# A change to a kernel

A Trainium2 kernel in raw Bass. Each change is traced through the code before it is run; then its result is given, and at the end why.

## The inputs

From the reference program:

~~~python
kernel_name = 'mk_adaln_ffn_d1_seqx_r4_1af548'
~~~

The reference program's inputs, by name, type and shape:

~~~text
x: float32 [64, 64, 256]
cond_1024: float32 [64, 256]
L0_cond_gate_w: float32 [768, 4]
L0_cond_gate_b: float32 [4]
L0_cond_time_w: float32 [256, 8]
L0_cond_time_b: float32 [8]
L0_cond_ew1: float32 [4, 256, 1024]
L0_cond_eb1: float32 [4, 1024]
L0_cond_ew2: float32 [4, 1024, 256]
L0_cond_eb2: float32 [4, 256]
L0_cond_sw1: float32 [256, 1024]
L0_cond_sb1: float32 [1024]
L0_cond_sw2: float32 [1024, 256]
L0_cond_sb2: float32 [256]
L0_ffn_index_b: int32 [512]
L0_ffn_index_t: int32 [512]
L0_ffn_sw1: float32 [128, 256]
L0_ffn_sb1: float32 [128]
L0_ffn_sw2: float32 [128, 256]
L0_ffn_sb2: float32 [128]
L0_ffn_sw3: float32 [256, 128]
L0_ffn_sb3: float32 [256]
L0_ffn_s_ln_g: float32 [128]
L0_ffn_s_ln_b: float32 [128]
L0_ffn_sg_w: float32 [1, 256]
L0_ffn_sg_b: float32 [1]
L0_ffn_eg_w: float32 [8, 256]
L0_ffn_eg_b: float32 [8]
L0_ffn_exp_bias: float32 [8]
L0_ffn_ew1: float32 [8, 128, 256]
L0_ffn_eb1: float32 [8, 128]
L0_ffn_ew2: float32 [8, 128, 256]
L0_ffn_eb2: float32 [8, 128]
L0_ffn_ew3: float32 [8, 256, 128]
L0_ffn_eb3: float32 [8, 256]
L0_ffn_sel_ln_g: float32 [128]
L0_ffn_sel_ln_b: float32 [128]
~~~

## The kernel

This version passes the check below. Parts that the changes do not touch are left out, as marked.

~~~python
from contextlib import ExitStack, contextmanager
import concourse.bass as bass
from concourse import mybir
F32 = mybir.dt.float32
F16 = mybir.dt.float16
I32 = mybir.dt.int32
ACT = mybir.ActivationFunctionType
ALU = mybir.AluOpType
AX = mybir.AxisListType
P = 128
NB, NT, D = 64, 64, 256
TOK = NB * NT
H = 1024
E, SH = 4, 4
DB, HB = D // P, H // P
HEAD = NT // 3
HP = HEAD + (NT - 2 * HEAD)
WS = 1024.0
# ... lines 19 to 31 left out
NSLOT = -(-(NR * SLOTS + sum(LEAD)) // 4) * 4
# ... lines 33 to 36 left out
XC = TOK + SEG + 2
WE = 8192
FE, FH, M = 8, 128, 512
MG = M // P
EPS = 1e-5
ROUND = 12582912.0
NJ = FE + 1
# ... lines 44 to 49 left out
FC = 512
NQ = TOK // FC
NH = 2 * NQ
# ... lines 53 to 56 left out
def program(nc, a):
    with ExitStack() as ctx:
        def sb(name, shape, dt=F32):
            return ctx.enter_context(nc.sbuf_tensor(name, shape, dt))
        def sem(name):
            return ctx.enter_context(nc.semaphore(name))
        W = sb("W", [P, (E + 1) * WE], F16)
        X = sb("X", [P, 2 * DB, XC], F16)
        acc = sb("acc", [P, DB, COLS])
        hbuf = sb("hbuf", [P, 2, 2, HB, CH], F16)
        h32 = sb("h32", [P, 4, 2 * CH])
        xs = sb("xs", [P, 2, 2 * DB, CH], F16)
        ytmp = sb("ytmp", [P, 2, DB, CH])
        ident = sb("ident", [P, P])
        onesm = sb("onesm", [P, P])
        tri = sb("tri", [P, P])
        stage = sb("stage", [P, 2, 1024])
        F0 = sb("F0", [P, 1024], F16)
        V0 = sb("V0", [P, 2, D], F16)
        w3e = sb("w3e", [P, FE, D])
# ... lines 77 to 79 left out
        vals = sb("vals", [P, MG, 4], F16)
# ... lines 81 to 86 left out
        fb1 = sb("fb1", [P, NJ])
        fb2 = sb("fb2", [P, NJ])
        gam = sb("gam", [P, 2])
# ... lines 90 to 98 left out
        xtok = X[:, :, 1:1 + TOK].rearrange("p k (b t) -> p k b t", t=NT)
# ... lines 100 to 110 left out
        oh16 = prep[:, MX:MX + MG * MX // 2].bitcast(F16).rearrange("p (g s) -> p g s", g=MG)
# ... lines 112 to 122 left out
        w30, vg, ce8w = f0w[:, 0:D], f0w[:, D:2 * D], f0w[0:FE, D:2 * D]
        late = [acc[:, 1, q * CB * BS:(q + 1) * CB * BS] for q in range(12, 15)]
        b3e, betrep, mean0, b3s = late[0][0:FE, 0:D], late[1][:, 0:P], late[1][:, P:2 * P], late[2][:, 0:D]
# ... lines 126 to 129 left out
        betm = xsw[:, 4 * NSLOT:4 * NSLOT + 2 * FE * FE].bitcast(F32).rearrange("p (e f) -> p e f", f=FE)
        yw = ytmp[:, :, :, :].rearrange("p a b c -> p (a b c)")
        lhs = yw[:, 0:260].bitcast(F16).rearrange("p (u k c) -> p u k c", u=2, k=2)
# ... lines 133 to 136 left out
        ps1 = [ctx.enter_context(nc.psum_tensor(f"ps_hidden{j}", [P, 512], F32)) for j in range(4)]
        psy2 = ctx.enter_context(nc.psum_tensor("ps_out", [P, 2, 512], F32))
        psy = [psy2[:, j, :] for j in range(2)]
        psg = ctx.enter_context(nc.psum_tensor("ps_small", [P, 512], F32))
        pst = ctx.enter_context(nc.psum_tensor("ps_turn", [P, 512], F32))
        zeros = hbuf[:, 0, 0, 0:2, :].rearrange("p h c -> p (h c)")
        def w1(e, part, db, hb):
            return W[:, bass.ds(e * WE + (part * 2048 + db * 1024 + hb * P), P)]
        def w2(e, part, hb, db):
            return W[:, bass.ds(e * WE + (4096 + part * 2048 + hb * D + db * P), P)]
        def fw(part, which, db):
            at = (part * 2 + which) * 2 * P + db * P
# ... lines 149 to 246 left out
        SW = W32[:, 0:E * WE // 2]
        def take(base, lo, shape, dt=F32):
            n = 1
            for s in shape:
                n *= s
            words = n if dt is not F16 else n // 2
            v = base[:, lo:lo + words]
            if dt is not F32:
                v = v.bitcast(dt)
            names = "abc"[:len(shape)]
            if len(shape) == 1:
                return v
            return v.rearrange(f"p ({' '.join(names)}) -> p {' '.join(names)}",
                               **{c: s for c, s in zip(names, shape)})
        GC = NJ * P
        CR, GR = 3, 6
        chl = take(SW, 0, [CR, 2 * DB, FC], F16)
        ghl = take(SW, 3072, [GR, 2, FC], F16)
        s32 = take(SW, 6144, [2, FC])
        g32 = take(SW, 7168, [2, FC])
        sq = take(SW, 8192, [2, FC])
# ... lines 268 to 273 stand in the diff
        gcg32 = take(hw, 2 * GC, [GC])
        sqg = h32[:, :, :].rearrange("p a b -> p (a b)")[:, 0:GC]
        xw = X[:, :, :].bitcast(F32)
        moe, moe2, xg = yw[:, 0:D], yw[:, D:2 * D], yw[:, 2 * D:3 * D]
        ce8 = yw[0:FE, 3 * D:4 * D]
        stf = stage[:, :, :].rearrange("p a b -> p (a b)")
        ctab = stf[0:1, 0:MX].bitcast(I32)
        rwr = take(stf, 640, [DB, 9])
        rb = stf[:, 668:677]
        eb = stf[:, 680:688]
        io8 = stf[:, 690:698]
        fb2s = stf[:, 700:701]
        rlg = stf[:, 712:721]
        rsg = stf[:, 724:733]
        rsel = stf[:, 736:744]
        rcand = stf[:, 748:756]
        roh = stf[:, 760:768]
        rm = stf[:, 772:782]
        rse = stf[:, 790:798]
        rstdg = stf[:, 800:800 + NJ]
        tmg = stf[:, 812:812 + NJ]
        rstd = stf[:, 836:836 + NQ * MG]
        tms = stf[:, 868:868 + 2 * MG]
        qms = stf[:, 876:876 + 2 * MG]
        sums2 = stf[:, 884:884 + NQ * MG]
# ... lines 299 to 304 stand in the diff
        misc_in, w3s_in, ce8_in, xg_in = sem("misc_in"), sem("w3s_in"), sem("ce8_in"), sem("xg_in")
        x_rows_in = [sem(f"x_rows_in{q}") for q in range(NQ)]
        const2_ready = sem("const2_ready")
        c_hi, c_lo = sem("c_hi"), sem("c_lo")
        s_ready, g_made, g_hi, g_ready = sem("s_ready"), sem("g_made"), sem("g_hi"), sem("g_ready")
        c_done, sq_ready = sem("c_done"), sem("sq_ready")
# ... lines 311 to 316 stand in the diff
        score_ready, diff_ready, mix_ready = sem("score_ready"), sem("diff_ready"), sem("mix_ready")
        hot2_ready, hot_turned, hot_taken, pick_mm = (sem("hot2_ready"), sem("hot_turned"), sem("hot_taken"),
                                                      sem("pick_mm"))
# ... lines 320 to 326 stand in the diff
        def product(which, j):
            n = (j + 1) // 2
            c = (j - SETS[n][0] + which * 2) * P
            return ps1[2 + n % 2][:, c:c + P]
        def centre_bank(n):
            return (ps1[3][:, :], ps1[2][:, :], psy[0][:, 0:P])[n]
        def last_bank(j):
            bank = (ps1[3][:, :], ps1[2][:, :], psy[0], pst[:, :], psg[:, :])[j // 2]
            return bank[:, j % 2 * D:(j % 2 + 1) * D]
        def row_bank(k, n):
            pair = (ps1[0], ps1[1]) if k in (5, 7) else (pst, psg)
            return pair[n // 2][:, n % 2 * D:(n % 2 + 1) * D]
        def fwg(j, which, db):
# ... lines 340 to 343 left out
        def halves(k, part):
            return chl[:, k % CR, part * DB:(part + 1) * DB, :].rearrange("p d (b t) -> p d b t", t=NT)
# ... lines 346 to 354 left out
        def stage2_loads(sp):
            def rows_in(j):
                s = (NPIECE + j) % 2
                if j < 2:
                    sp.wait_ge(r_split, NPIECE - 1 + j)
                else:
                    sp.wait_ge(xc_out[s], 16 * (j // 2))
                sp.dma_start(stage[:, s, :].rearrange("p (n d) -> p n d", d=D),
                             a["xR"][j * FC:(j + 1) * FC, :].rearrange("(n p) d -> p n d", p=P)) \
                    .then_inc(xc_in[s], 16)
            def rows_out(j):
                s = (NPIECE + j) % 2
                sp.wait_ge(xc_made, j + 1)
                sp.dma_start(a["xc"][j], stage[:, s, :]).then_inc(xc_out[s], 16)
            rows_in(0)
            for j in range(1, NQ):
                rows_in(j)
                rows_out(j - 1)
            rows_out(NQ - 1)
            for s in range(2):
                sp.wait_ge(xc_out[s], 16 * (NQ // 2))
            sp.wait_ge(key_ready, 1)
            sp.dma_start(a["keys"].rearrange("(g p) -> p g", p=P), f4[:, 8, :],
                         allow_slow_non_contiguous=True).then_inc(key_out, 16)
            sp.wait_ge(key_out, 16)
            sp.dma_start(keyrow, a["keys"].partition_broadcast(P)).then_inc(key_in, 16)
            sp.wait_ge(rows_ready, 1)
            sp.dma_start(a["gcols"].rearrange("(g p) -> p g", p=P), gcol,
                         allow_slow_non_contiguous=True).then_inc(gcol_out, 16)
            sp.wait_ge(gcol_out, 16)
            sp.dma_start(ctab, a["gcols"].unsqueeze(0)).then_inc(misc_in, 16)
            for dst, src in ((rwr, a["rw"]), (rb, a["rb"].partition_broadcast(P)),
                             (eb, a["eb"].partition_broadcast(P))):
                sp.dma_start(dst, src).then_inc(misc_in, 16)
            sp.wait_ge(ce8_out, 16)
            sp.wait_ge(summed_all, 1)
            for k in range(NQ):
                if k == NQ - 1:
                    sp.wait_ge(late_done, 2)
                sp.dma_start(xw[:, :, k * D:(k + 1) * D],
                             a["xc"][k].rearrange("p (n d) -> p n d", d=D)).then_inc(x_rows_in[k], 16)
                if k == 1:
                    sp.dma_start(fwr, a["fw"]).then_inc(fwr_in, 16)
                    sp.dma_start(w3s, a["w3t"][:, 0:D]).then_inc(w3s_in, 16)
                    sp.dma_start(ce8, a["ce8"]).then_inc(ce8_in, 16)
            out = a["out"].rearrange("(k n p) d -> p k n d", p=P, n=MG)
            for k in range(NQ):
                for h in range(2):
# ... lines 403 to 408 stand in the diff
                if k == NQ - 1:
                    act.wait_ge(late_done, 2)
                if k >= CR:
                    act.wait_ge(ab_done[1], k - CR + 1)
                nc.scalar.activation(halves(k, 0), summed(k), ACT.Copy).then_inc(c_hi, 1)
            def silu(k):
                act.wait_ge(ab_done[0], k + 1)
                if k >= 2:
                    act.wait_ge(g_made, k - 1)
                nc.scalar.activation(s32[:, k % 2, :], ps1[0][:, :], ACT.Silu,
                                     bias=fb1[:, 0:1], scale=1.0 / WS).then_inc(s_ready, 1)
            def square(k):
                act.wait_ge(c_done, k + 1)
                for n in range(MG):
                    i = nc.scalar.activation(sq[:, k % 2, n * P:(n + 1) * P], psy[k % 2][:, n * P:(n + 1) * P],
                                             ACT.Square, accum_out=sums2[:, k * MG + n:k * MG + n + 1])
                i.then_inc(sq_ready, 1)
            def g_high(k):
# ... lines 427 to 429 left out
                nc.scalar.activation(ghl[:, k % GR, 0, :], g32[:, k % 2, :], ACT.Copy,
                                     scale=1.0 / WS).then_inc(g_hi, 1)
            def gsilu(g, n):
                act.wait_ge(gab_done, g * 5 + (n + 1))
                for j in range(SETS[n][0], SETS[n][0] + SETS[n][1]):
                    i = nc.scalar.activation(sg[:, j * P:(j + 1) * P], product(0, j), ACT.Silu,
                                             bias=fb1[:, j:j + 1])
                i.then_inc(gs_ready, 1)
            def score(g):
                act.wait_ge(logit_ready, g + 1)
                nc.scalar.activation(rsg, rlg, ACT.Sigmoid).then_inc(score_ready, 1)
            def mix(g):
                act.wait_ge(diff_ready, g + 1)
# ... lines 443 to 452 stand in the diff
                act.wait_ge(sq_ready, 2 * q + 6)
                two = slice((2 * q + 4) * MG, (2 * q + 6) * MG)
                nc.scalar.activation(roots2[:, two], sums2[:, two], ACT.Sqrt, bias=epss,
                                     scale=WS * WS / FH).then_inc(root_made, 1)
            def groot(g):
                act.wait_ge(gvar_taken, g + 1)
                nc.scalar.activation(tmg, tmg, ACT.Sqrt).then_inc(groot_made, 1)
            act.wait_ge(misc_in, 4 * 16)
            cols = [act.alloc_register(f"act_column{j}") for j in range(16)]
            act.wait_ge(summed_all, 1)
            c_high(0)
            c_high(1)
            for at in range(P - ACOLS, P, 16):
                act.load(cols, ctab[0:1, at:at + 16])
                for j, x in enumerate(cols):
                    col = act.snap(x, min_val=0, max_val=COLS - 1)
                    i = nc.scalar.activation(cgT[:, :, at + j:at + j + 1], column(col), ACT.Copy)
            i.then_inc(cg_act, 1)
            for k in range(NQ):
                silu(k)
                if k + 2 < NQ:
# ... lines 474 to 483 left out
                    gsilu(0, 3)
                if k == 7:
                    mix(0)
                    gsilu(0, 4)
            root(0)
            square(NQ - 1)
            gcentre(0, 0)
            gcentre(0, 1)
            root(1)
            gcentre(0, 2)
            groot(0)
            def group(g):
                for n in range(5):
# ... lines 497 to 502 stand in the diff
            groups_of(act, group)
        def stage2_pe(pe, output_late):
            pe.wait_ge(const2_ready, 1)
            def first(k):
                pe.wait_ge(c_hi, k + 1)
                for which in range(2):
                    if k >= 1:
                        pe.wait_ge((s_ready, g_made)[which], k)
                    n = 0
                    for xp, wp in ((0, 0), (0, 1), (1, 0)):
                        if which == 0 and xp == 1:
                            pe.wait_ge(c_lo, k + 1)
                        for db in range(DB):
                            mm = pe.matmul(ps1[which][:, :], fw(wp, which, db), chl[:, k % CR, 2 * xp + db, :],
                                           start=(n == 0), stop=(n == 5))
                            n += 1
                    mm.then_inc(ab_done[which], 1)
            def centre(k):
# ... lines 521 to 525 left out
                for n in range(MG):
                    for part in range(2):
                        mm = pe.matmul(psy[k % 2][:, n * P:(n + 1) * P], ghl[:, k % GR, part, n * P:(n + 1) * P], Cm,
                                       start=(part == 0), stop=(part == 1))
                mm.then_inc(c_done, 1)
            def second(k):
                if k >= 6:
                    pe.wait_ge(row_done, 2 * (k - 1))
                elif k == 5:
                    pe.wait_ge(g_made, NQ)
                elif k >= 1:
                    pe.wait_ge(row_done, 2 * k)
                for n in range(MG):
                    for i, (gp, vp) in enumerate(((0, 0), (0, 1), (1, 0))):
                        mm = pe.matmul(row_bank(k, n), ghl[:, k % GR, gp, n * P:(n + 1) * P], V0[:, vp, :],
                                       start=(i == 0), stop=(i == 2))
                mm.then_inc(u_done, 1)
            def router(g):
                pe.wait_ge(cg_pool, g + 1)
                pe.wait_ge(cg_act, 1)
                for db in range(DB):
                    pe.matmul(ps1[2][:, P:P + 9], cgT[:, db, :], rwr[:, db, :],
                              start=(db == 0), stop=(db == DB - 1))
            def gfirst(g, s):
                if s >= 2:
                    pe.wait_ge(gg_made, g * 5 + (s - 1))
                for j in range(SETS[s][0], SETS[s][0] + SETS[s][1]):
                    for which in range(2):
                        for db in range(DB):
                            mm = pe.matmul(product(which, j), fwg(j, which, db), cgT[:, db, :],
                                           start=(db == 0), stop=(db == DB - 1))
                mm.then_inc(gab_done, 1)
            def turn_hot(g):
                pe.wait_ge(hot2_ready, g + 1)
                pe.wait_ge(gg_made, g * 5 + 4)
                pe.transpose(ps1[3][0:FE, 0:P], roh, ident[:, :]).then_inc(hot_turned, 1)
            def gcentre(g, n):
                pe.wait_ge(gg_made, g * 5 + (4, 5, 5)[n])
                if n == 0:
                    pe.wait_ge(hot_taken, g + 1)
                if n == 2:
                    pe.wait_ge(sq_ready, NQ)
                j0, m = PARTS[n]
                pe.matmul(centre_bank(n), Cm32, gg[:, j0 * P:(j0 + m) * P], start=True,
                          stop=True).then_inc(gcen_done, 1)
            def gvariance(g):
                pe.wait_ge(gsq_ready, g * 3 + 3)
                for j in range(NJ):
                    mm = pe.matmul(psy[0][:, D + j:D + j + 1], sqg[:, j * P:(j + 1) * P], onesm[:, 0:1],
                                   start=True, stop=True)
                mm.then_inc(gvar_mm, 1)
# ... lines 577 to 594 stand in the diff
                first(k)
                if k == 6:
                    pe.wait_ge(fwr_in, 16)
                    router(0)
                    gfirst(0, 0)
                    gfirst(0, 1)
                centre(k - 1)
                if k >= 4:
                    second(k - 4)
                if k == 6:
# ... lines 605 to 612 stand in the diff
            for n in range(3):
                gcentre(0, n)
            pe.wait_ge(w3s_in, 16)
            pe.wait_ge(ce8_in, 16)
            pick(0)
            second(6)
            second(7)
            gvariance(0)
            gsecond(0)
            def group(g):
                pe.wait_ge(moe_ready, g)
                router(g)
                for s in range(5):
                    gfirst(g, s)
                turn_hot(g)
# ... lines 628 to 631 left out
                gsecond(g)
            groups_of(pe, group)
        def stage2_dve(dve, link, late_store):
            def c_low(k):
                dve.wait_ge(c_hi, k + 1)
                if k == NQ - 1:
                    dve.wait_ge(late_done, 2)
                nc.vector.tensor_tensor(halves(k, 1), summed(k), halves(k, 0), ALU.subtract).then_inc(c_lo, 1)
            def gated(k):
# ... lines 641 to 644 left out
                nc.vector.scalar_tensor_tensor(g32[:, k % 2, :], ps1[1][:, :], fb2s[:, 0:1], s32[:, k % 2, :],
# ... lines 646 to 654 left out
            def rows(k):
# ... lines 656 to 659 left out
                for n in range(MG):
# ... lines 661 to 663 left out
                    if n % 2 == 1:
                        i.then_inc(row_done, 1)
# ... lines 666 to 670 left out
            def glinks(g):
                def glink(i):
                    count[0] += 1
                    i.then_inc(gstep, 1)
                    dve.wait_ge(gstep, g * total[0] + count[0])
                return glink
            def logits(g):
                dve.wait_ge(gs_ready, g * 5 + 1)
                nc.vector.tensor_tensor(rlg, ps1[2][:, P:P + 9], rb, ALU.add).then_inc(logit_ready, 1)
# ... lines 680 to 685 left out
                                                       sg[:, j * P:(j + 1) * P], ALU.add, ALU.mult)
                i.then_inc(gg_made, 1)
            def choose(g):
                glink = glinks(g)
                dve.wait_ge(score_ready, g + 1)
                glink(nc.vector.tensor_tensor(rsel, rsg[:, 1:9], eb, ALU.add))
                glink(nc.vector.tensor_reduce(rm[:, 0:1], rsel, AX.X, ALU.max))
                glink(nc.vector.scalar_tensor_tensor(rcand, rsel, rm[:, 0:1], io8, ALU.is_equal, ALU.mult))
                glink(nc.vector.tensor_reduce(rm[:, 1:2], rcand, AX.X, ALU.min))
                nc.vector.tensor_scalar(roh, io8, rm[:, 1:2], None, ALU.is_equal).then_inc(hot2_ready, 1)
                dve.wait_ge(hot2_ready, g + 1)
                glink(nc.vector.tensor_tensor(rcand, roh, rsg[:, 1:9], ALU.mult))
                glink(nc.vector.tensor_reduce(rm[:, 5:6], rcand, AX.X, ALU.add))
# ... lines 699 to 705 stand in the diff
                glink(nc.vector.tensor_scalar(rm[:, 3:4], rm[:, 6:7], 0.5, 0.5, ALU.mult, ALU.add))
                glink(nc.vector.tensor_scalar(rm[:, 4:5], rm[:, 6:7], -0.5, 0.5, ALU.mult, ALU.add))
                dve.wait_ge(xg_in, g * 16 + 16)
                glink(nc.vector.scalar_tensor_tensor(moe, c0b, rm[:, 3:4], xg, ALU.mult, ALU.add))
                glink(nc.vector.tensor_scalar(rse, roh, rm[:, 4:5], None, ALU.mult))
            def groots_in(g):
                dve.wait_ge(gvar_mm, g + 1)
                nc.vector.tensor_scalar(tmg, psy[0][:, D:D + NJ], 1.0 / FH, EPS, ALU.mult,
                                        ALU.add).then_inc(gvar_taken, 1)
            def groots(g):
                glink = glinks(g)
# ... lines 717 to 746 stand in the diff
            c_low(1)
            late_store(0)
            begin()
            for k in range(NQ):
                gated(k)
                if k + 2 < NQ:
                    c_low(k + 2)
                if k == 6:
                    ggated(0, 0)
                g_low(k)
                if k == 0:
                    late_store(1)
                if k == 4:
                    rows(0)
                if k == 5:
                    rows(1)
                if k == 6:
                    ggated(0, 1)
                    rows(2)
# ... lines 766 to 779 stand in the diff
            groots_in(0)
            groots(0)
            mixed(0)
            end()
            def group(g):
                begin()
                for n in range(5):
                    ggated(g, n)
                choose(g)
# ... lines 789 to 794 stand in the diff
            groups_of(dve, group)
        def stage2_pool(pool, link):
            pool.wait_ge(rows_ready, 1)
            link(nc.gpsimd.tensor_scalar(Cm32, ident[:, :], -1.0 / FH, None, ALU.add))
            link(nc.gpsimd.tensor_copy(Cm, Cm32))
            nc.gpsimd.memset(epss, EPS * WS * WS)
            nc.gpsimd.iota(io8, pattern=[[1, FE]], base=-FE, channel_multiplier=0,
                           allow_small_or_imprecise_dtypes=True).then_inc(const2_ready, 1)
            regs = [pool.alloc_register(f"pool_column{j}") for j in range(48)]
            groups = pool.value_load(tab[0:1, NR * ROW + 2:NR * ROW + 3], min_val=1, max_val=MGX)
            def addresses(g, at, j):
                pool.load(regs[j:j + 16], ctab[0:1, g * P + at:g * P + at + 16])
                return [pool.snap(x, min_val=0, max_val=COLS - 1) for x in regs[j:j + 16]]
# ... lines 808 to 820 left out
            def roots(q):
# ... lines 822 to 829 left out
                link(nc.gpsimd.tensor_scalar(tms, sums2[:, two], 1.0 / FH, EPS, ALU.mult, ALU.add))
# ... lines 831 to 837 left out
            def scatter(g):
                pool.wait_ge(moe_ready, g + 1)
                nc.gpsimd.indirect_dma_start(
                    out=a["out"], out_offset=bass.IndirectOffsetOnAxis(ap=sid[:, g:g + 1], axis=0),
                    in_=moe, in_offset=None, bounds_check=TOK - 1, oob_is_err=False).then_inc(scat_done, 16)
# ... lines 843 to 870 left out
        def _(sp):
            for n, (dram, place, *_) in enumerate(opening):
                sp.dma_start(place, dram).then_inc(start_in[n], 16)
                if n == 1:
                    for dst, src in ((b1[:, :], a["b1"]), (b2[:, :], a["b2"])):
                        sp.dma_start(dst, src).then_inc(first_in, 16)
            for q in range(1, 8):
                sp.dma_start(x32[:, :, q * 512:(q + 1) * 512],
                             a["xT"][:, :, q * 512:(q + 1) * 512]).then_inc(x_in[q], 16)
            for dst, src in ((gw, a["gate_w"].rearrange("(k p) e -> p k e", p=P)),
                             (tw, a["time_w"].rearrange("(k p) e -> p k e", p=P)),
                             (gb[:, :], a["gate_b"].partition_broadcast(NB)),
                             (tb[:, :], a["time_b"].partition_broadcast(NB)),
                             (fb1[:, :], a["fb1"]), (fb2[:, :], a["fb2"]), (gam[:, :], a["gam"]), (bet[:, :], a["bet"])):
                sp.dma_start(dst, src).then_inc(small_in, 16)
            sp.dma_start(cond[:, :, :], a["condT"]).then_inc(cond_in, 16)
            sp.dma_start(kint[:, 0, :], a["index_b4"]).then_inc(idx_in, 16)
            sp.dma_start(kint[:, 1, :], a["index_t4"]).then_inc(idx_in, 16)
            for dst, src in ((w30, a["w3t"][:, 0:D]), (b3s, a["b3s"].partition_broadcast(P)), (b3e, a["b3e"]),
                             (w3e[:, :, :], a["w3t"][:, D:NJ * D].rearrange("p (j d) -> p j d", d=D))):
                sp.dma_start(dst, src).then_inc(w3_in, 16)
            for n in range(NPIECE):
                if n >= 2:
                    sp.wait_ge(r_split, n - 1)
# ... lines 895 to 898 left out
                sp.dma_start(dst, src).then_inc(wr_in[n % 2], 16)
            sp.wait_ge(ce_made, 1)
            sp.dma_start(a["ce8"], ce8w).then_inc(ce8_out, 16)
            stage2_loads(sp)
        @block.scalar
        def _(act):
            def open_high(start, end):
                for n in range(start, end):
                    src, hi, lo, scale = opening[n][2:]
                    act.wait_ge(start_in[n], 16)
                    nc.scalar.activation(hi, src, ACT.Copy, scale=scale).then_inc(start_hi, 1)
# ... lines 910 to 912 left out
            def gelus(g, e, size=CH, js=range(4)):
                first = isinstance(g, int) and g == 0
                for j in js:
# ... lines 916 to 918 left out
                    for k in range(2):
                        hb = 2 * j + k
                        i = nc.scalar.activation(
                            h32[:, j, k * size:(k + 1) * size], ps1[j][:, k * size:(k + 1) * size],
                            ACT.Gelu_apprx_tanh, bias=b1[:, bass.ds(e * HB + hb, 1)], scale=1.0 / WS)
                    i.then_inc(h32_ready, 1)
            def store(g, parity):
                act.wait_ge(y_done, g + 1)
                for db in range(DB):
                    i = nc.scalar.activation(
                        atok[:, db, bass.ds(g * CB, CB), :],
                        psy[parity][:, db * CH:(db + 1) * CH].rearrange("p (b t) -> p b t", t=NT),
                        ACT.Identity, bias=b2[:, SH * DB + db:SH * DB + db + 1], scale=1.0 / WS)
                i.then_inc(y_taken, 1)
            def high_piece(e, k):
                act.wait_ge(wr_in[k % 2], e * 32 + 16 * (k // 2 + 1))
                at = k * 1024 + (2048 if k >= 2 else 0)
                nc.scalar.activation(W[:, bass.ds(e * WE + at, 1024)], stage[:, k % 2, :], ACT.Copy,
                                     scale=WS).then_inc(hi_ready, 1)
            def high_f0():
                act.wait_ge(wr_in[0], 16 * (2 * E + 1))
                nc.scalar.activation(F0[:, 0:512], stage[:, 0, 0:512], ACT.Copy, scale=WS).then_inc(hi_ready, 1)
            def high_x(q):
                act.wait_ge(x_in[q], 16)
                src, hi, lo = x_piece(q)
                nc.scalar.activation(hi, src, ACT.Copy).then_inc(x_high, 1)
# ... lines 945 to 954 left out
            nc.scalar.activation(silc[:, :, :], cond[:, :, :], ACT.Exp, scale=-1.0).then_inc(cond_exp, 1)
# ... lines 956 to 979 left out
            for g in range(9, NS1 - 1):
                gelus(g + 1, SH)
                store(g, g % 2)
                if g == 10:
                    act.wait_ge(ce_mm, 1)
                    nc.scalar.activation(V0[:, 0, :], psy[1][:, D:2 * D], ACT.Copy).then_inc(v_hi, 1)
            def expert_of(eng, r):
                return eng.value_load(tab[0:1, bass.ds(r * ROW + SLOTS, 1)], min_val=0, max_val=E - 1)
            def bias(n, e, parity, size):
# ... lines 989 to 991 left out
                for db in range(DB):
                    i = nc.scalar.activation(
                        ytmp[:, bass.ds(parity, 1), db, 0:size].rearrange("p o c -> p (o c)"),
                        psy2[:, bass.ds(parity, 1), db * size:(db + 1) * size].rearrange("p o c -> p (o c)"),
                        ACT.Identity, bias=b2[:, bass.ds(e * DB + db, 1)], scale=1.0 / WS)
# ... lines 997 to 1019 left out
        def _(pe):
            def hidden(g, e, rhs, size=CH):
                first = isinstance(g, int) and g == 0
                for j in range(4):
# ... lines 1024 to 1027 left out
                    for k in range(2):
                        hb = 2 * j + k
                        out = ps1[j][:, k * size:(k + 1) * size]
                        n = 0
                        for wp, xp in ((0, 0), (0, 1), (1, 0)):
                            for db in range(DB):
                                mm = pe.matmul(out, w1(e, wp, db, hb), rhs(xp, db),
                                               start=(n == 0), stop=(n == 5))
                                n += 1
                    mm.then_inc(l1_done, 1)
            def hidden_shared(g):
                if isinstance(g, int) and g % 2 == 0 and g >= 2:
                    pe.wait_ge(x_split, g // 2)
                hidden(g, SH, lambda xp, db: X[:, 2 * xp + db, bass.ds(g * CH + 1, CH)])
# ... lines 1042 to 1046 left out
            def output(g, e, parity, size=CH, between=None):
# ... lines 1048 to 1050 left out
                for db in range(DB):
# ... lines 1052 to 1055 left out
                    for hb in range(HB):
                        for wp, hp in ((0, 0), (0, 1), (1, 0)):
                            h = hbuf[:, bass.ds(parity, 1), hp, hb, 0:size].rearrange("p o c -> p (o c)")
                            mm = pe.matmul(out, w2(e, wp, hb, db), h, start=(n == 0), stop=(n == 3 * HB - 1))
                            n += 1
                mm.then_inc(y_done, 1)
# ... lines 1062 to 1083 left out
            for k in range(DB):
                mm = pe.matmul(psg[0:NB, 8:8 + 2 * E], silc[:, k, :], tw[:, k, :], start=(k == 0), stop=(k == DB - 1))
            mm.then_inc(gate_mm, 1)
# ... lines 1087 to 1090 left out
            pe.matmul(psg[0:NB, 8:8 + E], onesm[0:NB, 0:NB], G[:, 9, :], start=True, stop=True).then_inc(rank_mm, 1)
# ... lines 1092 to 1096 left out
            for u in range(2):
                if u == 1:
# ... lines 1099 to 1101 left out
                    pe.matmul(psy[1][:, D:2 * D], mean0, vg, start=True, stop=True)
                    for f in range(FE):
                        mm = pe.matmul(psy[1][0:FE, 0:D], betm[:, f, :], w3e[:, f, :],
                                       start=(f == 0), stop=(f == FE - 1))
                    mm.then_inc(ce_mm, 1)
                pe.wait_ge(hot_ready, u + 1)
                for part in range(2):
                    pe.matmul(psg[0:1, 0:NSLOT], lhs[:, u, part, 0:1], hot[:, u, :],
                              start=(u == 0 and part == 0), stop=(u == 1 and part == 1))
                for part in range(2):
                    mm = pe.matmul(pst[:, 0:NSLOT], lhs[:, u, part, 1:1 + P], hot[:, u, :],
                                   start=(u == 0 and part == 0), stop=(u == 1 and part == 1))
                mm.then_inc(tab_mm, 1)
# ... lines 1115 to 1134 left out
            def place():
# ... lines 1136 to 1139 left out
                pe.matmul(psg[:, 2 * MG:4 * MG], onesm[:, :], both, start=True, stop=True).then_inc(place_mm, 1)
            def pack():
                pe.wait_ge(place_ready, 1)
                for j in range(MGX):
                    for g in range(MG):
                        mm = pe.matmul(psg[:, 16 + 4 * j:20 + 4 * j], oh16[:, g, j * P:(j + 1) * P], vals[:, g, :],
                                       start=(g == 0), stop=(g == MG - 1))
                mm.then_inc(pack_mm, 1)
# ... lines 1148 to 1186 left out
            def hidden_late(n):
                at = 1 + TOK - (NL - n) * CH
                hidden(late + n, SH, lambda xp, db: X[:, 2 * xp + db, at:at + CH])
# ... lines 1190 to 1198 left out
        def _(dve):
# ... lines 1200 to 1204 left out
            def open_low(start, end):
                for n in range(start, end):
                    src, hi, lo, scale = opening[n][2:]
                    dve.wait_ge(start_hi, n + 1)
                    if scale == 1.0:
                        i = nc.vector.tensor_tensor(lo, src, hi, ALU.subtract)
                    else:
                        i = nc.vector.scalar_tensor_tensor(lo, src, scale, hi, ALU.mult, ALU.subtract)
# ... lines 1213 to 1215 left out
            def splits(g, parity, size=CH, js=range(4)):
                if not (isinstance(g, int) and g < 2):
                    dve.wait_ge(y_done, g - 1)
                for j in js:
                    dve.wait_ge(h32_ready, g * 4 + (j + 1))
                    src = h32[:, j, 0:2 * size].rearrange("p (k t) -> p k t", k=2)
                    hi, lo = (hbuf[:, bass.ds(parity, 1), part, 2 * j:2 * j + 2, 0:size]
                              .rearrange("p o k t -> p (o k) t") for part in range(2))
                    nc.vector.tensor_copy(hi, src).then_inc(h_hi, 1)
                    dve.wait_ge(h_hi, g * 4 + (j + 1))
                    nc.vector.tensor_tensor(lo, src, hi, ALU.subtract).then_inc(h_ready, 1)
# ... lines 1227 to 1236 left out
            def sums(q):
# ... lines 1238 to 1240 left out
                for r, (lo, hi) in enumerate(((0, HEAD), (HEAD, HP), (HP, NT))):
                    i = nc.vector.tensor_reduce(gsum[:, :, r, q * 8:(q + 1) * 8], v[:, :, :, lo:hi],
                                                AX.X, ALU.add)
                i.then_inc(sums_done, 1)
            def low_x(q):
                dve.wait_ge(x_high, q)
                src, hi, lo = x_piece(q)
                nc.vector.tensor_tensor(lo, src, hi, ALU.subtract).then_inc(x_split, 1)
# ... lines 1249 to 1299 left out
            link(nc.vector.tensor_reduce(G[:, 3, 1:2], G[:, 2, :], AX.X, ALU.max))
            nc.vector.tensor_scalar(G[:, 3, 0:1], G[:, 3, 1:2], -1.0, None, ALU.mult).then_inc(gate_log, 1)
            dve.wait_ge(gate_exp, 1)
            link(nc.vector.tensor_reduce(G[:, 3, 2:3], G[:, 4, :], AX.X, ALU.add))
            link(nc.vector.reciprocal(G[:, 3, 3:4], G[:, 3, 2:3]))
            link(nc.vector.tensor_scalar(G[:, 6, :], G[:, 4, :], G[:, 3, 3:4], None, ALU.mult))
            for n, (score, pick) in enumerate(((6, 7), (10, 8))):
                link(nc.vector.tensor_reduce(G[:, 11, n:n + 1], G[:, score, :], AX.X, ALU.max))
                link(nc.vector.scalar_tensor_tensor(G[:, 12, :], G[:, score, :], G[:, 11, n:n + 1], G[:, 20, :],
                                                    ALU.is_equal, ALU.mult))
                link(nc.vector.tensor_reduce(G[:, 13, n:n + 1], G[:, 12, :], AX.X, ALU.min))
# ... lines 1311 to 1332 left out
            link(nc.vector.tensor_reduce(G[:, 18, :], gcnt[:, :, :], AX.X, ALU.add))
# ... lines 1334 to 1372 left out
            link(nc.vector.tensor_reduce(even, evens, AX.X, ALU.add))
# ... lines 1374 to 1380 left out
            nc.vector.tensor_tensor(ce8w, psy[1][0:FE, 0:D], b3e, ALU.add).then_inc(ce_made, 1)
            nc.vector.tensor_tensor(V0[:, 1, :], psy[1][:, D:2 * D], V0[:, 0, :], ALU.subtract).then_inc(v_taken, 1)
# ... lines 1383 to 1402 left out
            def index():
                dve.wait_ge(idx_in, 2 * 16)
                for q in range(2):
                    dve.wait_ge(xc_out[q], 16 * (NQ // 2))
# ... lines 1407 to 1419 left out
            def compare(lo, hi):
                dve.wait_ge(key_in, 16)
                dve.wait_ge(iot_ready, 1)
                for m in range(lo, hi):
                    link(nc.vector.scalar_tensor_tensor(kcmp, keyrow, kb[:, m:m + 1], iot[:, MX - M:MX],
                                                        ALU.is_equal, ALU.mult))
                    link(nc.vector.tensor_reduce(f4[:, 0, m:m + 1], kcmp, AX.X, ALU.min))
# ... lines 1427 to 1459 left out
            def listed():
                dve.wait_ge(pack_mm, 1)
                packed = psg[:, 16:16 + 4 * MGX].rearrange("p (g v u) -> p g v u", v=2, u=2)
                link(nc.vector.tensor_reduce(f5[:, 0, :], packed[:, :, 0, :], AX.X, ALU.add))
                link(nc.vector.tensor_reduce(f5[:, 1, :], packed[:, :, 1, :], AX.X, ALU.add))
# ... lines 1465 to 1476 left out
                link(nc.vector.tensor_reduce(few, f4[0:1, 15, :], AX.X, ALU.add))
# ... lines 1478 to 1516 left out
            def extra_step(r, parity):
# ... lines 1518 to 1520 left out
                if 3 <= r < 3 + NQ:
# ... lines 1522 to 1551 left out
        def _(pool):
# ... lines 1553 to 1561 left out
            nc.gpsimd.tensor_scalar(gams[:, :], gam[:, :], WS, None, ALU.mult).then_inc(gain_ready, 1)
            link(nc.gpsimd.memset(X[:, :, 0:1], 0.0))
            link(nc.gpsimd.memset(X[:, :, 1 + TOK:XC], 0.0))
            link(nc.gpsimd.memset(onesm[:, :], 1.0))
            link(nc.gpsimd.affine_select(out=ident[:, :], in_=onesm[:, :], compare_op=ALU.is_equal, fill=0.0,
                                         base=0, pattern=[[1, P]], channel_multiplier=-1))
            link(nc.gpsimd.affine_select(out=tri[:, :], in_=onesm[:, :], compare_op=ALU.is_gt, fill=0.0,
# ... lines 1569 to 1586 left out
            link(nc.gpsimd.tensor_scalar(mean0, ident[:, :], -1.0 / FH, None, ALU.add))
            link(nc.gpsimd.tensor_scalar(betrep, onesm[:, :], bet[:, 0:1], None, ALU.mult))
            link(nc.gpsimd.memset(betm, 0.0))
            for e in range(FE):
# ... lines 1591 to 1594 left out
            def stage_columns(r, parity):
                if r == 14:
                    for q in range(2):
                        pool.wait_ge(xc_out[q], 16 * (NQ // 2))
# ... lines 1599 to 1603 left out
            def copy_columns(parity, slots):
                cols = [pool.snap(x, min_val=0, max_val=XC - SEG) for x in regs[0:slots]]
                for j in range(slots):
                    i = nc.gpsimd.tensor_copy(xs[:, parity, :, j * SEG:(j + 1) * SEG],
                                              X[:, :, bass.ds(cols[j], SEG)])
# ... lines 1609 to 1627 left out
def kernel(**inputs):
# ... lines 1629 to 1638 left out
    arrays = {
# ... lines 1640 to 1647 left out
        "fw": first.reshape(NJ, 2, FH, DB, P).transpose(4, 0, 1, 3, 2).reshape(P, NJ * 2 * DB * FH),
        "w3t": last.transpose(2, 0, 1).reshape(P, NJ * D),
        "fb1": rows(v["ffn_sb1"], v["ffn_eb1"]), "fb2": rows(v["ffn_sb2"], v["ffn_eb2"]),
        "gam": rows(v["ffn_s_ln_g"], v["ffn_sel_ln_g"]), "bet": rows(v["ffn_s_ln_b"], v["ffn_sel_ln_b"]),
        "b3s": v["ffn_sb3"], "b3e": v["ffn_eb3"],
        "rw": np.concatenate([v["ffn_sg_w"], v["ffn_eg_w"]]).T.reshape(DB, P, 9).transpose(1, 0, 2),
        "rb": np.concatenate([v["ffn_sg_b"], v["ffn_eg_b"]]), "eb": v["ffn_exp_bias"],
    }
    arrays = {n: np.ascontiguousarray(q) for n, q in arrays.items()}
    nc = bacc.Bacc("TRN2", target_bir_lowering=False, num_devices=1)
    a = {n: nc.dram_tensor(f"in_{n}", q.shape, mybir.dt.from_np(q.dtype), kind="ExternalInput").ap()
         for n, q in arrays.items()}
    a["out"] = nc.dram_tensor("out_rows", (TOK, D), F32, kind="ExternalOutput").ap()
# ... lines 1661 to 1666 stand in the diff
    got = np.asarray(r.results[0]["out_rows"]).reshape(NB, NT, D)
    return got[:, np.argsort(order), :]
~~~

## The check

Each version is built for the chip and then run in the instruction-level simulator with its race detector on. The run must end, and the outputs must be finite and agree with the reference within bounds. A version can fail by a data race, a semaphore race, a deadlock, NaN or inf, wrong values, a read of memory that it has not written, or a refusal by the build. The simulator fills memory that was never written with NaN and refuses most reads of bytes that still belong to an earlier tile. The race detector takes semaphore waits and drains, with what follows from them, as order. Queue order serves between TensorE's matmuls and transposes, except in the row-tile case below; on another engine it does not order a compute instruction's write after an earlier compute instruction's read, whatever the distance. It also counts as data races, when nothing orders them, two engines on one PSUM bank and 32-partition quadrant, reads included; two matmuls from different row tiles of one tiling mode into one bank and quadrant; and two Pool instructions in which different Q7 cores both read or both write the same 16 partitions, the cores being counted from each operand's start partition. A wait on an engine's compute instruction covers its earlier compute instructions. Most reads of SBUF or PSUM bytes last written under another tensor's name are refused, padding included.

## Change 1, to the kernel above

~~~diff
--- before.py
+++ after.py
@@ -268,6 +268,7 @@
         cgT = take(SW, 9216, [DB, P])
         w3s = take(SW, 9472, [D])
         fwr = take(SW, 9728, [NJ * 2 * DB * P])
+        mask = take(SW, 14336, [FE * P], F16)
         hw = hbuf[:, :, :, :, :].rearrange("p a b c d -> p (a b c d)").bitcast(F32)
         sg = take(hw, 0, [GC])
         gg = take(hw, GC, [GC])
@@ -299,6 +300,7 @@
         roots2 = stf[:, 916:916 + NQ * MG]
         epss = stf[:, 948:949]
         ohT = stf[0:FE, 1024:1024 + P]
+        ohT16 = take(stf, 1344, [P], F16)[0:FE, :]
         Cm32 = stf[:, 1152:1152 + P]
         Cm = take(stf, 1280, [P], F16)
         ab_done = [sem("a_done"), sem("b_done")]
@@ -311,6 +313,7 @@
         var_taken, gvar_taken = sem("var_taken"), sem("gvar_taken")
         u_done, row_done, out_done, scat_done = sem("u_done"), sem("row_done"), sem("out_done"), sem("scat_done")
         cg_act = sem("cg_act")
+        mask_out, mask_in, gmask_made = sem("mask_out"), sem("mask_in"), sem("gmask_made")
         cg_pool, fwr_in, late_done = sem("cg_pool"), sem("fwr_in"), sem("late_done")
         root_made, groot_made, root_step = sem("root_made"), sem("groot_made"), sem("root_step")
         logit_ready = sem("logit_ready")
@@ -320,7 +323,6 @@
         gab_done, gs_ready, gg_made = sem("gab_done"), sem("gs_ready"), sem("gg_made")
         gcen_done, gsq_ready, gvar_mm = sem("gcen_done"), sem("gsq_ready"), sem("gvar_mm")
         gu_done, moe_ready, gstep = sem("gu_done"), sem("moe_ready"), sem("gstep")
-        moe_step = [sem("moe_step0"), sem("moe_step1")]
         SETS = ((0, 1), (1, 2), (3, 2), (5, 2), (7, 2))
         PARTS = ((0, 4), (4, 4), (8, 1))
         MAGIC = float(0x5f3759df)
@@ -403,6 +405,11 @@
                     sp.wait_ge(row_done, 2 * k + h + 1)
                     sp.dma_start(out[:, k, 2 * h:2 * h + 2, :],
                                  xw[:, 2 * h:2 * h + 2, k * D:(k + 1) * D]).then_inc(out_done, 16)
+                if k == 2:
+                    sp.wait_ge(hot_taken, 1)
+                    sp.dma_start(a["hots"], ohT16).then_inc(mask_out, 16)
+                    sp.wait_ge(mask_out, 16)
+                    sp.dma_start(mask, a["hots"].rearrange("e t -> (e t)").partition_broadcast(P)).then_inc(mask_in, 16)
             sp.wait_ge(out_done, 16 * NH)
         def stage2_act(act):
             def c_high(k):
@@ -443,10 +450,8 @@
                 nc.scalar.activation(rm[:, 6:7], rm[:, 2:3], ACT.Tanh, scale=0.5).then_inc(mix_ready, 1)
             def gcentre(g, n):
                 act.wait_ge(gcen_done, g * 3 + (n + 1))
-                j0, j1 = PARTS[n][0], PARTS[n][0] + PARTS[n][1]
-                for lo, hi, gain in ((0, 1, 0), (1, 4, 1)) if n == 0 else ((j0, j1, 1),):
-                    nc.scalar.activation(gcg32[:, lo * P:hi * P], centre_bank(n)[:, (lo - j0) * P:(hi - j0) * P],
-                                         ACT.Copy, scale=gam[:, gain:gain + 1])
+                if n == 0:
+                    nc.scalar.activation(gcg32[:, 0:P], centre_bank(0)[:, 0:P], ACT.Copy, scale=gam[:, 0:1])
                 cols = slice(PARTS[n][0] * P, (PARTS[n][0] + PARTS[n][1]) * P)
                 nc.scalar.activation(sqg[:, cols], centre_bank(n), ACT.Square).then_inc(gsq_ready, 1)
             def root(q):
@@ -497,6 +502,10 @@
                     gsilu(g, n)
                 score(g)
                 mix(g)
+                act.wait_ge(hot_taken, g + 1)
+                nc.scalar.dma_start(a["hots"], ohT16).then_inc(mask_out, 16)
+                act.wait_ge(mask_out, g * 16 + 16)
+                nc.scalar.dma_start(mask, a["hots"].rearrange("e t -> (e t)").partition_broadcast(P)).then_inc(mask_in, 16)
                 for n in range(3):
                     gcentre(g, n)
                 groot(g)
@@ -577,18 +586,14 @@
             def pick(g):
                 pe.wait_ge(sq_ready, NQ)
                 pe.matmul(psy[1][:, D:2 * D], ohT, ce8, start=True, stop=True).then_inc(pick_mm, 1)
-            def gsecond(g, lo=0, hi=NJ):
-                if lo == 0:
-                    pe.wait_ge(gsq_ready, g * 3 + 2)
-                for j in range(lo, hi):
-                    if j == 4:
-                        pe.wait_ge(gvar_taken, g + 1)
-                    if j == 6:
-                        pe.wait_ge(row_done, 2 * NQ - 2)
-                    w = w3s if j == 0 else w3e[:, j - 1, :]
-                    mm = pe.matmul(last_bank(j), gcg32[:, j * P:(j + 1) * P], w, start=True, stop=True)
-                    if j % 2 == 1 or j == NJ - 1:
-                        mm.then_inc(gu_done, 1)
+            def gsecond(g):
+                pe.wait_ge(gsq_ready, g * 3 + 2)
+                pe.wait_ge(gmask_made, g * 3 + 3)
+                pe.matmul(last_bank(0), gcg32[:, 0:P], w3s, start=True, stop=True).then_inc(gu_done, 1)
+                for j in range(1, NJ):
+                    mm = pe.matmul(last_bank(2), gcg32[:, j * P:(j + 1) * P], w3e[:, j - 1, :],
+                                   start=(j == 1), stop=(j == NJ - 1))
+                mm.then_inc(gu_done, 1)
             first(0)
             output_late(1)
             for k in range(1, NQ):
@@ -605,8 +610,8 @@
                     gfirst(0, 2)
                     gfirst(0, 3)
                 if k == 7:
+                    turn_hot(0)
                     gfirst(0, 4)
-                    turn_hot(0)
             centre(NQ - 1)
             second(5)
             second(4)
@@ -699,7 +704,16 @@
                 nc.vector.tensor_tensor(rm[:, 2:3], rsg[:, 0:1], rm[:, 5:6], ALU.subtract).then_inc(diff_ready, 1)
             def take_hot(g):
                 dve.wait_ge(hot_turned, g + 1)
+                nc.vector.tensor_copy(ohT16, ps1[3][0:FE, 0:P])
                 nc.vector.tensor_copy(ohT, ps1[3][0:FE, 0:P]).then_inc(hot_taken, 1)
+            def gmask(g, n):
+                dve.wait_ge(gcen_done, g * 3 + (n + 1))
+                dve.wait_ge(mask_in, g * 16 + 16)
+                lo, hi = max(PARTS[n][0], 1), PARTS[n][0] + PARTS[n][1]
+                nc.vector.scalar_tensor_tensor(gcg32[:, lo * P:hi * P],
+                                               centre_bank(n)[:, (lo - PARTS[n][0]) * P:(hi - PARTS[n][0]) * P],
+                                               gam[:, 1:2], mask[:, (lo - 1) * P:(hi - 1) * P],
+                                               ALU.mult, ALU.mult).then_inc(gmask_made, 1)
             def weights(g):
                 glink = glinks(g)
                 dve.wait_ge(mix_ready, g + 1)
@@ -717,30 +731,19 @@
                 dve.wait_ge(groot_made, g + 1)
                 glink(nc.vector.reciprocal(rstdg, tmg))
                 glink(nc.vector.tensor_tensor(rse, rse, rstdg[:, 1:NJ], ALU.mult))
+                glink(nc.vector.tensor_reduce(rm[:, 7:8], rse, AX.X, ALU.add))
                 glink(nc.vector.tensor_tensor(rstdg[:, 0:1], rstdg[:, 0:1], rm[:, 3:4], ALU.mult))
             def picked(g):
+                glink = glinks(g)
                 dve.wait_ge(pick_mm, g + 1)
-                nc.vector.tensor_scalar(moe2, psy[1][:, D:2 * D], rm[:, 4:5], None, ALU.mult).then_inc(moe_step[1], 1)
-            def mixed(g, lo=0, hi=NJ):
-                if lo == 0:
-                    dve.wait_ge(gu_done, g * 5 + 1)
-                    nc.vector.scalar_tensor_tensor(moe, last_bank(0), rstdg[:, 0:1], moe, ALU.mult,
-                                                   ALU.add).then_inc(moe_step[0], 1)
-                for j in range(max(lo, 1), hi):
-                    if j == NJ - 1:
-                        dve.wait_ge(moe_step[1], g * 5 + 5)
-                        nc.vector.tensor_tensor(moe2, moe2, moe, ALU.add).then_inc(moe_step[0], 1)
-                    if j % 2 == 0:
-                        dve.wait_ge(gu_done, g * 5 + (j // 2 + 1))
-                    if j == NJ - 1:
-                        dve.wait_ge(moe_step[0], g * 5 + 5)
-                        nc.vector.scalar_tensor_tensor(moe, last_bank(j), rse[:, j - 1:j], moe2, ALU.mult,
-                                                       ALU.add).then_inc(moe_ready, 1)
-                        continue
-                    dve.wait_ge(moe_step[j % 2], g * 5 + (j + 1) // 2)
-                    part = (moe, moe2)[j % 2]
-                    nc.vector.scalar_tensor_tensor(part, last_bank(j), rse[:, j - 1:j], part, ALU.mult,
-                                                   ALU.add).then_inc(moe_step[j % 2], 1)
+                glink(nc.vector.scalar_tensor_tensor(moe, psy[1][:, D:2 * D], rm[:, 4:5], moe, ALU.mult, ALU.add))
+            def mixed(g):
+                glink = glinks(g)
+                dve.wait_ge(gu_done, g * 2 + 1)
+                glink(nc.vector.scalar_tensor_tensor(moe, last_bank(0), rstdg[:, 0:1], moe, ALU.mult, ALU.add))
+                dve.wait_ge(gu_done, g * 2 + 2)
+                nc.vector.scalar_tensor_tensor(moe, last_bank(2), rm[:, 7:8], moe, ALU.mult,
+                                               ALU.add).then_inc(moe_ready, 1)
             dve.wait_ge(misc_in, 4 * 16)
             link(nc.vector.tensor_scalar(fb2s, fb2[:, 0:1], WS, None, ALU.mult))
             c_low(0)
@@ -766,14 +769,16 @@
                     ggated(0, 2)
                     ggated(0, 3)
                     choose(0)
+            take_hot(0)
             rows(3)
-            take_hot(0)
             ggated(0, 4)
             weights(0)
             late_roots(2)
             rows(4)
             rows(5)
             picked(0)
+            for n in range(3):
+                gmask(0, n)
             late_roots(3)
             rows(6)
             rows(7)
@@ -789,6 +794,8 @@
                 weights(g)
                 take_hot(g)
                 picked(g)
+                for n in range(3):
+                    gmask(g, n)
                 groots_in(g)
                 groots(g)
                 mixed(g)
@@ -1661,6 +1668,7 @@
     a["xc"] = nc.dram_tensor("moved_rows", (NQ, P, MG * D), F32, kind="Internal").ap()
     a["ce8"] = nc.dram_tensor("expert_rows", (FE, D), F32, kind="Internal").ap()
     a["keys"] = nc.dram_tensor("row_keys", (M,), F32, kind="Internal").ap()
+    a["hots"] = nc.dram_tensor("hot_rows", (FE, P), F16, kind="Internal").ap()
     a["gcols"] = nc.dram_tensor("gather_columns", (MX,), I32, kind="Internal").ap()
     program(nc, a)
     r = run(nc, [{f"in_{n}": q for n, q in arrays.items()}], core_ids=[0])
~~~

### Trace

1. The hunks, in order.
- `mask`: F16, 1024 elements, `SW` words 14336 to 14847.
- `ohT16`: F16, `stf` words 1344 to 1407, partitions 0 to 7.
- New semaphores `mask_out`, `mask_in`, `gmask_made`; `moe_step` removed.
- SP at `k == 2`: waits `hot_taken`, stores `ohT16` to `a["hots"]`, reloads it broadcast into `mask`.
- ACT `gcentre`: only the copy of block 0 stays.
- ACT `group`: the same two DMAs for g ≥ 1.
- PE `gsecond`: block 0 into `last_bank(0)`, blocks 1 to 8 accumulated into `last_bank(2)`; the waits on `gvar_taken` (j = 4) and `row_done` (j = 6) are removed, and a wait on `gmask_made` is added.
- PE at `k == 7`: `turn_hot(0)` moves before `gfirst(0, 4)`.
- DVE: `take_hot` gains the `ohT16` copy; new `gmask` reads `centre_bank(n)` and writes `gcg32`.
- DVE `groots` gains a reduce into `rm[:, 7:8]`; `picked` and `mixed` are rewritten onto `moe`.
- DVE order: `take_hot(0)` before `rows(3)`; three `gmask` calls after `picked`, in both places.
- New DRAM tensor `hots` of shape (8, 128).

2. Placement. `fwr` holds 9·2·2·128 = 4608 words from 9728 and ends at 14336, where `mask` begins. `mask` ends at 14848, inside `SW` of 4·8192/2 = 16384 words. `Cm` covers `stf` words 1280 to 1343 and `ohT16` follows at 1344, inside 2048. `rm` has ten columns, and column 7 has no other printed user. No overlap appears. The operands are legal: both DMAs are F16 to F16, and `gmask` takes one PSUM tensor.

3. The banks. `centre_bank(0)` is `ps1[3]`, `centre_bank(1)` is `ps1[2]`, `centre_bank(2)` is `psy[0][:, 0:P]`. `last_bank(0)` is `ps1[3][:, 0:256]`. `last_bank(2)` has `j // 2 = 1` and `j % 2 = 0`, so it is `ps1[2][:, 0:256]`. All these accesses span 128 partitions, so every quadrant is touched.

4. Who reads `ps1[3]` after PE's `gcentre(0, 0)`?
- PE: `pe.matmul(centre_bank(n), ...).then_inc(gcen_done, 1)`.
- ACT: `act.wait_ge(gcen_done, g * 3 + (n + 1))`, then the copy of `centre_bank(0)[:, 0:P]` and the Square of the whole bank with `.then_inc(gsq_ready, 1)`.
- DVE, new: `gmask(0, 0)` waits `gcen_done ≥ 1` and `mask_in ≥ 16`, then reads columns 128 to 511 of the same bank (lo = 1, hi = 4).
Before the change only ACT read the centre banks in these lines. Now two engines read them, released by the same semaphore. The Trainium skill, "PSUM — Partial Sum Buffer", states that two engines on one bank and quadrant collide, read against read included, and at disjoint columns too. The check counts such a pair as a data race unless waits order it.

5. Is ACT's read ordered before `gmask(0, 0)`? ACT's order is `root(0)`, `square(7)`, `gcentre(0, 0)`, `gcentre(0, 1)`, `root(1)`, `gcentre(0, 2)`, `groot(0)`. The waits that DVE has passed by then:
- `gcen_done ≥ 1`: PE's `gcentre(0, 0)` waited on `gg_made` and `hot_taken`, both from DVE.
- `pick_mm ≥ 1` in `picked(0)`: `pick` waits `sq_ready ≥ 8`, which is ACT's `square(7)`, the instruction before `gcentre(0, 0)`. It covers earlier ACT work only. PE's first wait on `gsq_ready` is in `gvariance(0)`, after `pick(0)`, `second(6)` and `second(7)`.
- `mask_in ≥ 16`: SP waited `row_done ≥ 6` and `hot_taken ≥ 1`, both DVE increments from before this point.
- `mix_ready ≥ 1` in `weights(0)`: ACT's `mix(0)` at k = 7, earlier than `gcentre`.
- `rows(4)` and `rows(5)`: PE issues `second(5)` and `second(4)` before its `gcentre` calls.
- `late_roots(2)`: its body is left out, as are the waits in `rows`. The printed ACT increments near it are `root_made` by `root(0)`, before `gcentre(0, 0)`, and by `root(1)`, after `gcentre(0, 1)`. Two `late_roots` calls stand against two `root` calls, and `late_roots(3)` comes after the `gmask` calls.
No printed wait puts ACT's Square before the DVE read.

6. The opposite order? ACT's `gcentre(0, 0)` waits only on `gcen_done`, and `gmask_made` is awaited by PE alone, in `gsecond`. The pair on `ps1[3]` is unordered both ways.

7. The third trip does not depend on the omitted lines. `gmask(0, 2)` reads `psy[0][:, 0:128]` after `gcen_done ≥ 3`. ACT's `gcentre(0, 2)` reads the same bytes after the same count, and it follows `root(1)`, the last `root_made` increment. A wait on `root_made ≥ 2` would therefore not cover it. The next ACT increments are `gsq_ready` = 3 and `groot_made`, and DVE waits on `groot_made` only in `groots(0)`, later. A further pair exists on this bank: `gvariance` writes `psy[0][:, 256:265]` after `gsq_ready ≥ 3` and has no wait on `gmask_made`; that wait comes one call later, in `gsecond`. A PE write thus stands unordered against `gmask(0, 2)`'s read of the same bank.

8. Could a deadlock come first?
- `turn_hot(0)` needs `hot2_ready ≥ 1` and `gg_made ≥ 4`, which DVE gives in `ggated(0, 3)` and `choose(0)` before `take_hot(0)`.
- `gfirst(0, 4)` has n = 4 and writes `ps1[2]`, while `take_hot` reads `ps1[3]`: different banks.
- SP needs `row_done ≥ 6`, from `rows(2)`, then `hot_taken ≥ 1`; `mask_in` reaches 16 without any later DVE work.
- `gcen_done ≥ 3` needs `gg_made ≥ 5` from `ggated(0, 4)` and `sq_ready ≥ 8`, both available.
All waits up to `gmask(0, 2)` can be met, so the run reaches the conflicting reads.

9. The remaining places.
- `hot_taken` rides on the second copy, and a wait on it covers the `ohT16` copy.
- `gu_done` now counts 2 per group, matching `g * 2 + 1` and `g * 2 + 2`; `mask_out` and `mask_in` count 16 per group.
- `gsecond` overwrites `ps1[3]` and `ps1[2]` after `gsq_ready ≥ 3` (in `gvariance`) and `gmask_made ≥ 3`. The removed waits guarded `psy[0]`, `pst` and `psg`, which it no longer writes.
- Values: `mask[p, e·128 + t]` zeroes the columns of unchosen experts, the sum over j leaves the chosen one, and `rm[:, 7:8]` is the single non-zero entry of `rse`. The arithmetic agrees with the old form.
- In the code of groups g ≥ 1 the ACT/DVE pair of step 4 repeats.

10. Weighing. Space, operands, counts and arithmetic close, and no deadlock precedes the new reads. The fault is the missing order between DVE's `gmask` and ACT's `gcentre` on the centre banks: first on `ps1[3]` by the printed lines, and on `psy[0]` whatever `late_roots(2)` waits for, with the `gvariance` write as a second pair. The detector goes by waits, so the finding holds on every schedule. The forecast is a data race, a PSUM bank conflict in group 0.

Verdict before the run: it fails with a data race (chance of passing: 4 in 100).

### Result

The version failed with a data race.

~~~text
PsumBankConflict: PSUM bank conflict (core 0): DVE READ(ps_hidden3) and the earlier Activation READ(ps_hidden3) both use PSUM bank 3, partitions 0-31, and nothing orders them: the earlier instruction is Activation instruction #613 and engine DVE is only synchronized with Activation instructions through #611.
Prior Instruction I-4589 : ACT Activation out=[dt.float32@h32_set:[[2048, 128], [1, 512]]] in=[dt.float32@ps_hidden3_set:[[512, 128], [1, 512]], 0, 1, 0] func=ActivationFunctionType.Square  update:S[gsq_ready]++1
Current Instruction I-29640 : DVE TensorScalarPtr wait:S[mask_in]>=16 out=[dt.float32@hbuf_set+2432:[[4096, 128], [1, 384]]] in=[dt.float32@ps_hidden3_set+128:[[512, 128], [1, 384]], dt.float32@gam_set+1:[[2, 128], [1, 1]], dt.float16@W_set+28672:[[40960, 128], [1, 384]]] op0=AluOpType.mult reverse0=False op1=AluOpType.mult reverse1=False apply_transpose=False is_tensor_scalar_addr=False is_scalar_tensor_tensor=True is_tensor_tensor_scan=False negate_second_output=False  update:S[gmask_made]++1
~~~

## Trying a fix

Steps 4 to 7 found this: ACT Square #613 and DVE `gmask` both read `ps_hidden3`, bank 3, while DVE has passed ACT only through #611. `gmask` must follow `gsq_ready`; step 7's second pair needs `gvariance` to await `gmask_made`.

~~~diff
--- before.py
+++ after.py
@@ -580,4 +580,5 @@
             def gvariance(g):
                 pe.wait_ge(gsq_ready, g * 3 + 3)
+                pe.wait_ge(gmask_made, g * 3 + 3)
                 for j in range(NJ):
                     mm = pe.matmul(psy[0][:, D + j:D + j + 1], sqg[:, j * P:(j + 1) * P], onesm[:, 0:1],
@@ -708,5 +709,5 @@
                 nc.vector.tensor_copy(ohT, ps1[3][0:FE, 0:P]).then_inc(hot_taken, 1)
             def gmask(g, n):
-                dve.wait_ge(gcen_done, g * 3 + (n + 1))
+                dve.wait_ge(gsq_ready, g * 3 + (n + 1))
                 dve.wait_ge(mask_in, g * 16 + 16)
                 lo, hi = max(PARTS[n][0], 1), PARTS[n][0] + PARTS[n][1]
~~~

Each Square follows its `gcen_done` wait and the block 0 copy, so `gsq_ready` orders both ACT reads and the PE write before `gmask`. The added wait keeps `gvariance` off `psy[0]`. ACT's three calls need nothing from `gmask`, and `pick(0)` precedes `gvariance(0)`, so group 0 has no cycle. The left-out order of `pick` and `gvariance` in later groups is the main deadlock risk, beside a later race hidden so far. A pass is likely. Chance of passing: 84 in 100.

The patched version passed the check.

The pass confirms the `gsq_ready` order for the pair that the message named, in the simulator only, since the patched version was not run on a chip. The patch cures it and keeps the whole change. The added wait in `gvariance` closes a pair that no run showed, so it is not proven alone. It gives up any overlap of `gvariance` with `gmask(0, 2)`. The similar wait in `gsecond(0)` is now already met.

## Why change 1 failed

The deciding rule comes from the message and from the Trainium skill, "PSUM — Partial Sum Buffer": two engines on one bank and quadrant collide, reads included. Before the change only ACT read the results of PE's `gcentre` after `gcen_done`, so no such pair existed.

A chip would be harmed whenever the two reads overlap: that page reports an error status and mostly wrong data for colliding readers. Not run on a chip.

The trace in hindsight. The forecast was right, and steps 4 to 6 decided it. Step 5 rested partly on the left-out bodies of `late_roots` and `rows` and said so; the message settles that doubt for `ps1[3]`. Step 7 named two further pairs on `psy[0]`, neither shown by a run. The patched version orders both: `gmask(0, 2)` waits for `gsq_ready` = 3, and `gvariance` waits for `gmask_made` = 3 in group 0. Its pass also supports step 9's mask arithmetic, in the simulator only.

To carry over. When a change gives a PSUM bank and quadrant a reader on a second engine, check that waits put one reader after the other, directly or through other engines. Waiting on the same matmul semaphore alone leaves the two readers unordered on the bank.
